# A change to a kernel

A Trainium2 kernel in raw Bass. Each change is traced through the code before it is run; then its result is given, and at the end why.

## The inputs

From the reference program:

~~~python
kernel_name = 'mk_adaln_d2_jaxref_r8_0e26ff'
~~~

The reference program's inputs, by name, type and shape:

~~~text
L0_attn_x: float32 [4, 1024, 128]
L0_attn_W_in: float32 [128, 512]
L0_attn_b_in: float32 [512]
L0_attn_conv_w: float32 [256, 1, 4]
L0_attn_conv_b: float32 [256]
L0_attn_A: float32 [256, 16]
L0_attn_C: float32 [256, 16]
L0_attn_Dp: float32 [256]
L0_attn_W_out: float32 [256, 128]
L0_attn_b_out: float32 [128]
L0_ffn_w_ln1: float32 [128]
L0_ffn_Wq: float32 [128, 1024]
L0_ffn_Wkva: float32 [128, 48]
L0_ffn_Wkvb: float32 [16, 512]
L0_ffn_Wo: float32 [1024, 128]
L0_ffn_w_ln2: float32 [128]
L0_ffn_Wgate: float32 [128, 8]
L0_ffn_expert_bias: float32 [8]
L0_ffn_Wg: float32 [8, 128, 64]
L0_ffn_Wu: float32 [8, 128, 64]
L0_ffn_Wd: float32 [8, 64, 128]
L0_ffn_sWg: float32 [1, 128, 64]
L0_ffn_sWu: float32 [1, 128, 64]
L0_ffn_sWd: float32 [1, 64, 128]
L0_c: float32 [4, 128]
L0_wmod: float32 [128, 768]
L1_attn_Wd_q_w: float32 [128, 64]
L1_attn_Wd_q_b: float32 [64]
L1_attn_Wu_q_w: float32 [64, 128]
L1_attn_Wu_q_b: float32 [128]
L1_attn_Wq_r_w: float32 [64, 128]
L1_attn_Wq_r_b: float32 [128]
L1_attn_Wk_r_w: float32 [128, 128]
L1_attn_Wk_r_b: float32 [128]
L1_attn_Wd_kv_w: float32 [128, 64]
L1_attn_Wd_kv_b: float32 [64]
L1_attn_Wu_k_w: float32 [64, 128]
L1_attn_Wu_k_b: float32 [128]
L1_attn_Wu_v_w: float32 [64, 128]
L1_attn_Wu_v_b: float32 [128]
L1_attn_Wo_w: float32 [128, 128]
L1_attn_Wo_b: float32 [128]
L1_ffn_Wr: float32 [128, 8]
L1_ffn_W1: float32 [8, 128, 512]
L1_ffn_b1: float32 [8, 512]
L1_ffn_W2: float32 [8, 512, 128]
L1_ffn_b2: float32 [8, 128]
L1_ffn_fw1: float32 [128, 512]
L1_ffn_fb1: float32 [512]
L1_ffn_fw2: float32 [512, 128]
L1_ffn_fb2: float32 [128]
L1_c: float32 [4, 128]
L1_wmod: float32 [128, 768]
~~~

## The kernel

This version passes the check below. Parts that the changes do not touch are left out, as marked.

~~~python
import numpy as np
from contextlib import ExitStack, contextmanager
import concourse.bass as bass
from concourse import mybir
F32 = mybir.dt.float32
BF16 = mybir.dt.bfloat16
ALU = mybir.AluOpType
ACT = mybir.ActivationFunctionType
AX = mybir.AxisListType
B, T, D = 4, 1024, 128
N = B * T
E = 256
NS = 16
H = 16
HG = 4
NG = H // HG
CH = 512
# ... lines 18 to 40 left out
def semaphore(nc, ctx, name):
    ctx.sems.append(nc.alloc_semaphore(name))
    return ctx.sems[-1]
def begin(nc, S, A):
    with stage(nc) as ctx:
        def sb(name, shape):
            return ctx.enter_context(nc.sbuf_tensor("b_" + name, shape, F32))
        def sem(name):
            return semaphore(nc, ctx, "b_" + name)
        cT, cs, wm = sb("cT", [D, 2, B]), sb("cs", [D, 2, B]), sb("wm", [D, 2, 6 * D])
        sign, mag = sb("sign", [D, B]), sb("mag", [D, B])
        xc, sq, rows = sb("xc", [D, N]), sb("sq", [D, N]), sb("rows", [D, 128])
# ... lines 53 to 60 left out
        def mod_cols(l):
            lo = (1 - l) * T
# ... lines 63 to 153 left out
def mean_rows(pe, S, ps, sq, b):
    for k in range(4):
        for c in range(2):
            h, q = 4 * (b // 2) + k, 2 * (b % 2) + c
            at = b * T + c * CH + k * 128
            last = pe.matmul(ps[32 * q:32 * q + 32, 0:128], S.mean_sel[:, h, :], sq[:, at:at + 128], start=(h == 0), stop=(h == 2 * B - 1))
    return last
def spread_rows(pe, S, ps, rows, pair):
    for k in range(4):
        for q in range(4):
            h, at = 4 * pair + k, pair * 2 * T + q * CH + k * 128
            last = pe.matmul(ps[:, at:at + 128], S.spread[32 * q:32 * q + 32, h, :], rows[32 * q:32 * q + 32, :], start=True, stop=True)
    return last
def layernorm(nc, S, l, kind, issue=None, absorb=False):
# ... lines 168 to 171 left out
        rows = ctx.enter_context(nc.sbuf_tensor(f"rows{l}{kind}", [D, 128], F32))
# ... lines 173 to 231 left out
def rmsnorm(nc, S, src, dst, weight, name, issue=None):
    with stage(nc) as ctx:
        sq = ctx.enter_context(nc.sbuf_tensor(f"sq_{name}", [D, N], F32))
        rows = ctx.enter_context(nc.sbuf_tensor(f"rows_{name}", [D, 128], F32))
        ps = ctx.enter_context(nc.psum_tensor(f"ps_{name}", [D, N], F32))
        squared, squared_dve, meansq, root, inverted, spread = [semaphore(nc, ctx, f"{name}_{x}") for x in
# ... lines 238 to 270 left out
def recurrent(nc, S, A):
    PAD = 3
    with ExitStack() as outer:
# ... lines 274 to 283 left out
        with stage(nc) as ctx:
            ROUNDS, TOLERANCE, STEPS, LOADS = 6, 1e-5, 64, 2 + 2 * 4 + 1
# ... lines 286 to 292 left out
            ps_last = ctx.enter_context(nc.psum_tensor("ps_last", [128, CH], F32))
            ps_y = [ps[1 + e // 2][:, (e % 2) * CH:(e % 2 + 1) * CH] for e in range(4)]
            ps_o = [ps[0][:, 0:CH], ps[0][:, CH:T], u[:, :], ps_last[:, :]]
            GROUP = [[(b, c) for c in range(2) for b in (odd, odd + 2)] for odd in range(2)]
            ORDER = (1, 0, 2, 3)
            loaded, padded, projected, evacuated, tapped, convolved, driven, stepped = [
                semaphore(nc, ctx, "ssm_" + x) for x in
                ("loaded", "padded", "projected", "evacuated", "tapped", "convolved", "driven", "stepped")]
            started, added, tanh_done, squared, residual, sloped, scanned, crossed, corrected = [
                semaphore(nc, ctx, "newton_" + x) for x in
# ... lines 303 to 305 left out
            read, skipped, gated_first, gated, out_ready, joined = [
                semaphore(nc, ctx, f"ssm_{x}") for x in ("read", "skipped", "gated_first", "gated", "out", "joined")]
            block = ctx.enter_context(nc.Block())
            @block.sync
            def _(sp):
# ... lines 311 to 313 left out
                for j in range(4):
                    for odd in range(2):
                        lo = 32 * j + NS * odd
# ... lines 317 to 523 left out
    def sb(name, shape):
        return ctx.enter_context(nc.sbuf_tensor("l_" + name, shape, F32))
# ... lines 526 to 532 left out
    W.count = 12
# ... lines 534 to 547 left out
def latent_scores(nc, S, A, xn):
    R, M, KT, NGR = 16, 17, T // 128, B * NG
    NQ, NOB, NB, PR, NFIRST = 3, 4, 3, 6, 6
    STEPS = [(c, kt, max(c * CH, kt * 128), (c + 1) * CH - max(c * CH, kt * 128)) for c in range(2) for kt in range(4 * c + 4)]
    NI = len(STEPS)
    FIRST = sum(s[0] == 0 for s in STEPS)
    DIAGONAL = [i for i, (c, kt, q0, _) in enumerate(STEPS) if q0 == kt * 128]
    ND = len(DIAGONAL)
    NORM_AT = FIRST
# ... lines 557 to 569 left out
    def beside_units(n):
# ... lines 571 to 573 left out
        at = {i: [] for i in range(0, NI, 2)}
# ... lines 575 to 588 left out
    units = [("q", 0, p, 0) for p in range(2)] + max_units(0, (0,))
# ... lines 590 to 593 left out
    TURN_FROM, SCORES_FROM = FIRST_HALF + 2, FIRST_HALF + 5
# ... lines 595 to 599 left out
    units = units[:SCORES_FROM]
# ... lines 601 to 603 left out
        for k, (key, _) in enumerate(places):
# ... lines 605 to 634 left out
    tiles = 0
# ... lines 636 to 655 left out
    with stage(nc) as ctx:
        def sb(name, shape, dt=F32):
            return ctx.enter_context(nc.sbuf_tensor("l_" + name, shape, dt))
        def sem(name):
            return semaphore(nc, ctx, "l_" + name)
        W = S.latent
        Wq, Wk, Wl, Wvo, cos, sin, one_row, mask = W.Wq, W.Wk, W.Wl, W.Wvo, W.cos, W.sin, W.one_row, W.mask
        Q = [sb(f"Q{i}", [128, 2, 2, CH]) for i in range(NQ)]
        Qh = [sb(f"Qh{i}", [128, 2, T], BF16) for i in range(2)]
        Ql = [sb(f"Ql{i}", [128, 2, T], BF16) for i in range(2)]
        K = [sb(f"K{i}", [128, T]) for i in range(2)]
        Kh = [sb(f"Kh{i}", [128, T], BF16) for i in range(2)]
        Kl = [sb(f"Kl{i}", [128, T], BF16) for i in range(2)]
        V = [sb(f"V{i}", [128, KT, M]) for i in range(B)]
        P = [sb(f"P{i}", [128, 2, CH]) for i in range(PR - 2)] + [W.early[:, k * 2 * CH:(k + 1) * 2 * CH].rearrange("p (a c) -> p a c", a=2) for k in range(2)]
# ... lines 671 to 677 left out
        m_half, m_neg = sb("m_half", [128, 2, 2, 2, KT]), [sb(f"m_neg{c}", [128, 2, 2, KT // 2]) for c in range(2)]
# ... lines 679 to 681 left out
        ps_o = ctx.enter_context(nc.psum_tensor("l_ps_o", [128, CH], F32))
        rows = sb("rows", [128, 128])
# ... lines 684 to 689 left out
        st_ready, consumed, selected, pv_done = sem("st_ready"), sem("consumed"), sem("selected"), sem("pv_done")
        m_ready, m_landed = sem("m_ready"), [sem("m_landed0"), sem("m_landed1")]
        m_turned = sem("m_turned")
        o_kept, sums_stored, flat_loaded, inverted = sem("o_kept"), sem("sums_stored"), sem("flat_loaded"), sem("inverted")
# ... lines 694 to 706 left out
        def _(sp):
# ... lines 708 to 720 left out
            def spread_sums(n):
# ... lines 722 to 731 left out
                at = 64 * (n % 2)
# ... lines 733 to 743 left out
        def _(pe):
            def tile(k):
                return ps_t[:, k % NB, :]
            def emit(u):
# ... lines 748 to 752 left out
                if kind == "max":
                    _, n, qt, p, lo, w = unit
# ... lines 755 to 796 left out
            def scores(n, i, p):
                c, kt, q0, w = STEPS[i]
# ... lines 799 to 809 left out
            def values(n, i):
                c, kt, q0, w = STEPS[i]
                pe.wait_ge(consumed, slot["s", n, i, 1] + 1)
                if i in DIAGONAL:
                    pe.wait_ge(selected, 2 * (n * ND + DIAGONAL.index(i) + 1))
                if kt == 0 and (n or i):
                    pe.wait_ge(o_kept, 2 * n + c)
                if i == 0 and n % NG == 0:
                    pe.wait_ge(tile_freed, v_tile[n // NG] + 1)
                final = i + 1 == NI or STEPS[i + 1][0] != c
                for j in range(HG):
                    last = pe.matmul(ps_o[32 * j:32 * j + M, q0 - c * CH:CH], V[n // NG][:, kt, :],
                                     P[(2 * (n * NI + i) + j // 2) % PR][:, j % 2, 0:w], start=(kt == 0), stop=final)
                last.then_inc(pv_done, 1)
# ... lines 824 to 840 left out
            def square_sums(b):
# ... lines 842 to 845 left out
                for k in range(4):
                    for c in range(2):
                        h, q, at = 4 * (b // 2) + k, 2 * (b % 2) + c, c * CH + k * 128
# ... lines 849 to 885 left out
            at = SCORES_FROM
# ... lines 887 to 963 left out
        def _(pool):
# ... lines 965 to 978 left out
            def part(u):
                if units[u][0] not in ("q", "k"):
                    return
                whole, high, low = place(u)
                pool.wait_ge(halved, turn_of[units[u]] + 1)
                pool.tensor_tensor(low, whole, high, ALU.subtract).then_inc(split, 1)
            def norm(w, c):
                cols, hi = slice(c * CH, (c + 1) * CH), 128 if w < 2 * B - 1 else 64
# ... lines 987 to 1009 left out
        def _(dve):
# ... lines 1011 to 1024 left out
            def take(u):
# ... lines 1026 to 1028 left out
                if kind == "max":
                    _, n, qt, p, lo, w = unit
# ... lines 1031 to 1041 left out
                if kind == "v":
                    dve.tensor_copy(V[x][:, :, 1:M], ps[:, 0:KT * R].rearrange("q (k r) -> q k r", r=R)).then_inc(tile_freed, 1)
# ... lines 1044 to 1057 left out
            def settle(h):
                tiles = slice(h % 2 * KT // 2, (h % 2 + 1) * KT // 2)
                dve.wait_ge(tile_freed, reduced_by[h])
                if h >= 2:
                    dve.wait_ge(m_turned, h - 1)
                dve.tensor_tensor(m_neg[h % 2][:, :, :, :], m_half[:, 0, :, :, tiles], m_half[:, 1, :, :, tiles], ALU.min).then_inc(m_ready, 1)
            def invert(n):
                dve.wait_ge(flat_loaded, 16 * (n + 1))
                dve.reciprocal(flat[n % 2][:, :], flat[n % 2][:, :]).then_inc(inverted, 1)
            def part_first(r):
                u = [u for u in range(len(units)) if turn_of.get(units[u]) == r][0]
                whole, high, low = place(u)
                dve.wait_ge(halved, r + 1)
                dve.tensor_tensor(low, whole, high, ALU.subtract).then_inc(split_first, 1)
            def divide_last(c):
                n, cols = NGR - 1, slice(c * CH, (c + 1) * CH)
# ... lines 1074 to 1083 left out
            ends = {t: x for x, t in reduced_by.items()}
            for u in range(len(units)):
                for n in range(1, NGR - 1):
                    if u == (3 * phase_from[n] + phase_from[n + 1]) // 4:
                        invert(n - 1)
# ... lines 1089 to 1094 left out
                if units[u][0] == "max" and tile_of[u] + 2 in ends:
                    settle(ends[tile_of[u] + 2])
            invert(NGR - 2)
# ... lines 1098 to 1101 left out
def head_weights(nc, ctx, S, A):
    def sb(name, shape):
        return ctx.enter_context(nc.sbuf_tensor("h_" + name, shape, F32))
# ... lines 1105 to 1109 left out
    W.count = 14
# ... lines 1111 to 1116 left out
    sp.dma_start(W.Wo[:, :, :], A["WoG1"].rearrange("p (g d) -> p g d", g=2)).then_inc(W.loaded, 16)
def head_attention(nc, S, A):
    M, KT, NGR, MP = 9, T // 128, B * NG, 3
    QP, KP = (0, 0, 0, 1, 1, 2), (0, 1, 2, 0, 1, 0)
# ... lines 1121 to 1127 stand in the diff
    for b in range(1, B):
        for k, (x, c) in enumerate(PROJECT):
            AT[(b - 1) * NG + k // 4, (1, 3, 9, 11)[k % 4]] = (x, b, c)
            SKIP.add(((b - 1) * NG + k // 4, (5, 7, 13, 15)[k % 4]))
    for b in range(B - 1):
        SKIP |= {((b + 1) * NG + g, i) for g in (2, 3) for i in (5,)}
# ... lines 1134 to 1140 stand in the diff
            if i in TURNS and 2 * n + 1 + TURNS.index(i) < 2 * NGR:
                order.append(("turn", 2 * n + 1 + TURNS.index(i)))
            order += [("s", n, i, p) for p in range(2)]
            if (n, i) in AT:
                order.append(AT[n, i])
    item = {x: k for k, x in enumerate(order)}
    sums1 = nc.dram_tensor("sums1", [NGR, 128, T], F32).ap()
    inv1 = nc.dram_tensor("inverse_sums1", [NGR, HG, T], F32).ap()
    with stage(nc) as ctx:
        def sb(name, shape, dt=F32):
            return ctx.enter_context(nc.sbuf_tensor("h_" + name, shape, dt))
        def sem(name):
            return semaphore(nc, ctx, "h_" + name)
        W = S.head
        Wd, bd, Wk, Wo, bv = W.Wd, W.bd, W.Wk, W.Wo, W.bv
        G = S.heads
        ct, a_, Q, K, V, loads = G.ct, G.a, G.Q, G.K, G.V, G.loads
        bo = sb("bo", [D, B])
        P = [sb(f"P{i}", [128, 2, CH]) for i in range(PR)]
        o = [sb(f"o{i}", [128, T]) for i in range(NOB)]
        packed = [sb(f"packed{i}", [128, T]) for i in range(2)]
        inv = [sb(f"inv{i}", [128, T]) for i in range(2)]
# ... lines 1163 to 1169 stand in the diff
        m_row = [sb(f"m_row{c}", [HG * MP * KT // 2, 128], BF16) for c in range(2)]
        ps_st = [ctx.enter_context(nc.psum_tensor(f"h_ps_st{i}", [128, 2, CH], F32)) for i in range(2)]
        ps_max = ctx.enter_context(nc.psum_tensor("h_ps_max", [128, NB, CH], F32))
        ps_o = ctx.enter_context(nc.psum_tensor("h_ps_o", [128, CH], F32))
        cleared, bias_made, bias_read = sem("cleared"), sem("bias_made"), sem("bias_read")
        st_ready, consumed, pv_done, queries_made = sem("st_ready"), sem("consumed"), sem("pv_done"), sem("queries_made")
# ... lines 1176 to 1181 stand in the diff
        inv_stored, inv_loaded, normed, joined = sem("inv_stored"), sem("inv_loaded"), sem("normed"), sem("joined")
        o_packed = sem("o_packed")
        ln_made, ln_moved, ln_squared, ln_rows, ln_root, ln_inverted, ln_spread, ln_scaled, joined_last, ln_squared_early = [
            sem(x) for x in ("ln_made", "ln_moved", "ln_squared", "ln_rows", "ln_root", "ln_inverted", "ln_spread", "ln_scaled", "joined_last", "ln_squared_early")]
        LN_AT = {KT - 3: (0, 0), KT - 1: (0, 1), KT + 2: (1, 0), KT + 4: (1, 1)}
        ln_sq = [o[0][:, :], o[1][:, :]] + [P[k][:, :, :].rearrange("p a c -> p (a c)") for k in range(2)]
        ln_whole = [ps_st[k][:, :, :].rearrange("p a c -> p (a c)") for k in range(2)]
        ln_beside = ps_max[:, 1:3, :].rearrange("p a c -> p (a c)")
        block = ctx.enter_context(nc.Block())
        @block.sync
        def _(sp):
            def load(n):
                if n >= NBUF:
                    sp.wait_ge(pv_done, (n - NBUF + 1) * NI)
                load_part(sp, S, n, 1)
                load_part(sp, S, n, 0)
            def place_maxima(n, c):
                sp.wait_ge(consumed, item["turn", 2 * n + c] + 1)
                for j in range(HG):
                    lo, count = 64 * (j % 2) + D6, MP * KT // 2
                    sp.dma_start(Q[n % NBUF][lo:lo + MP, j // 2, c * CH:(c + 1) * CH].rearrange("x (k c) -> x k c", c=128),
                                 m_row[c][j * count:(j + 1) * count, :]).then_inc(m_landed[c], 16)
            def fetch_sums(n):
                sp.wait_ge(o_kept, 2 * n + 2)
# ... lines 1206 to 1210 left out
            def spread_sums(n):
# ... lines 1212 to 1214 left out
                if n >= 2 * NG:
                    sp.wait_ge(normed, 2 * (n // NG - 1))
                    sp.wait_ge(consumed, item["out", n // NG - 2, 1] + 1)
                if n:
                    sp.wait_ge(o_packed, 16 * n)
                at = 32 * (n % NG)
                sp.dma_start(inv[n // NG % 2][at:at + 32, :], inv1[n].unsqueeze(1).broadcast_to([HG, 8, T])).then_inc(inv_loaded, 16)
                sp.dma_start(packed[n // NG % 2][at:at + 32, :], sums1[n].rearrange("(j r) t -> j r t", r=32)[:, 0:8, :]).then_inc(o_packed, 16)
            place_maxima(0, 0)
            for n in range(NGR):
# ... lines 1225 to 1227 left out
                if n % NG < 2 and n // NG + 1 < B:
                    sp.wait_ge(consumed, item[("ka", "x")[n % NG], n // NG + 1, 1] + 1)
# ... lines 1230 to 1243 left out
                elif NGR - 5 < n < NGR - 1:
# ... lines 1245 to 1247 left out
        def _(pe):
            def free_slot(x):
                if x >= 2:
                    pe.wait_ge(consumed, x - 1)
                return ps_st[x % 2]
            def product(key):
                kind, b, c = key
                to = free_slot(item[key])[:, :, :].rearrange("p a c -> p (a c)")
# ... lines 1256 to 1259 left out
                elif kind == "ka":
                    last = pe.matmul(to[:, 0:CH], Wk[:, :], S.hT[:, batch(b, c)], start=True, stop=True)
                elif kind == "x":
                    pe.wait_ge(consumed, item["ct", b, c] + 1)
# ... lines 1264 to 1266 left out
                last.then_inc(st_ready, 1)
            def output(key):
                _, b, c = key
# ... lines 1270 to 1286 stand in the diff
                pe.transpose(to[0:HG * MP * KT // 2, 0, 0:64].bitcast(BF16), m_parts[h % 2][:, :, :, :].rearrange("p j x k -> p (j x k)"),
                             S.ident_bf[:, :]).then_inc(m_turned, 1)
            def scores(n, i, p):
                c, kt = i // KT, i % KT
                to = free_slot(item["s", n, i, p])
                if kt == 0 and p == 0:
                    pe.wait_ge(m_landed[c], 16 * HG * (n + 1))
                for a in range(2):
                    rows = slice(64 * a, 64 * a + D6 + MP)
# ... lines 1296 to 1310 stand in the diff
                if kind == "center":
                    last = center_batch(pe, S, to, b, (half,))
                elif kind == "rows":
                    pe.wait_ge(squared, b - 1)
                    last = batch_rows(pe, S, to, sq[b % 2], pieces)
                else:
                    pe.wait_ge(row_inverted, b - 1)
                    last = batch_spread(pe, S, to, rows[b % 2], pieces)
                if half:
                    last.then_inc(st_ready, 1)
            def idle_products(count):
                for _ in range(count):
                    pe.matmul(ps_o[:, 0:128], S.ident[:, :], W.cos[:, 0:128], start=True, stop=True)
# ... lines 1324 to 1330 stand in the diff
                  .then_inc(spread_last, 1)
            def out_last(c, last):
                cols = slice(c * CH, (c + 1) * CH)
                if last:
                    pe.wait_ge(normed_last, 2 * (c + 1))
                    pe.matmul(ps_max[:, 1 + c, :], Wo[:, 1, :], o[(NGR - 1) % NOB][:, cols], start=False, stop=True).then_inc(out_made, 1)
                else:
                    pe.wait_ge(normed, 2 * B)
                    pe.matmul(ps_max[:, 1 + c, :], Wo[0:96, 0, :], packed[(B - 1) % 2][0:96, cols], start=True, stop=False)
            def ln_center(to, b, c):
                pe.matmul(to, S.center[:, :], S.xT[:, batch(b, c)], start=True, stop=True).then_inc(ln_made, 1)
            def ln_center_early(b, c):
                k = 2 * b + c
# ... lines 1344 to 1350 stand in the diff
                q, h = 2 * (b % 2) + c, 4 * (b // 2)
                for k in range(4):
                    last = pe.matmul(to[32 * q:32 * q + 32, 0:128], S.mean_sel[:, h + k, :], ln_sq[b][:, c * CH + k * 128:c * CH + (k + 1) * 128],
                                     start=(start and k == 0), stop=(stop and k == 3))
                return last
            def ln_spread_rows(to, b):
                for k in range(4):
                    for c in range(2):
                        q, h = 2 * (b % 2) + c, 4 * (b // 2) + k
                        last = pe.matmul(to[:, c * CH + k * 128:c * CH + (k + 1) * 128], S.spread[32 * q:32 * q + 32, h, :],
                                         rows[b // 3][32 * q:32 * q + 32, :], start=True, stop=True)
# ... lines 1362 to 1402 stand in the diff
                    elif key:
                        product(key)
                        next_maxima()
                    if n == NGR - 1 and i == KT + 1:
                        spread_last_sums(0)
                    if n == NGR - 1 and i == NI - 3:
                        out_last(0, False)
# ... lines 1410 to 1416 stand in the diff
            pe.wait_ge(joined, 2 * (B - 1))
            pe.wait_ge(consumed, len(order))
            for c in range(2):
# ... lines 1420 to 1422 left out
            pe.wait_ge(o_kept, 2 * NGR)
            pe.wait_ge(ln_squared_early, 4)
            for c in range(2):
                ln_mean_rows(ps_o, 0, c, True, False)
            out_last(1, True)
            for c in range(2):
                ln_mean_rows(ps_o, 1, c, True, True)
# ... lines 1430 to 1432 left out
            ln_mean_rows(ps_o, 2, 0, False, True)
            ln_mean_rows(ps_o, 2, 1, False, True).then_inc(ln_rows, 1)
            pe.wait_ge(normed_last, 4)
            pe.wait_ge(ln_squared, 2)
            ln_mean_rows(ps_max[:, 0, :], 3, 0, True, True)
            pe.wait_ge(ln_squared, 3)
            ln_mean_rows(ps_max[:, 0, :], 3, 1, True, True).then_inc(ln_rows, 1)
# ... lines 1440 to 1448 left out
        def _(act):
            def evict(key):
                kind, b, c = key
                x, cols = item[key], slice(c * CH, (c + 1) * CH)
# ... lines 1453 to 1456 left out
                if kind == "ct":
                    act.activation(ct[:, cols], ps[:, 0:CH], ACT.Identity, bias=bd[:, 0:1]).then_inc(consumed, 1)
                elif kind == "ka":
                    act.activation(a_[1][:, cols], ps[:, 0:CH], ACT.Identity, bias=S.vec("Wk_r_b")).then_inc(consumed, 1)
                elif kind == "x":
                    move_keys_queries(act, S, ps, c, consumed)
                elif kind == "y":
                    act.wait_ge(queries_made, 2 * (b - 1) + c + 1)
                    move_values_queries(act, S, ps, b, c, consumed)
                else:
                    if b:
                        act.wait_ge(joined, 2 * b)
                    act.activation(moved[:, cols], ps[:, 0:CH], ACT.Identity, bias=bo[:, b:b + 1], scale=S.mod[:, 1, 2, b:b + 1]).then_inc(consumed, 1)
            def turned(h):
                act.wait_ge(m_turned, h + 1)
                if h >= 2:
                    act.wait_ge(m_landed[h % 2], 16 * HG * (h // 2))
                act.activation(m_row[h % 2][:, :], ps_st[item["turn", h] % 2][0:HG * MP * KT // 2, 0, 0:64].bitcast(BF16), ACT.Identity)\
                   .then_inc(consumed, 1)
            def keep(n, c):
                act.wait_ge(pv_done, n * NI + (c + 1) * KT)
                if n >= NOB:
                    act.wait_ge(sums_stored, 16 * (n - NOB + 1))
                act.activation(o[n % NOB][:, c * CH:(c + 1) * CH], ps_o[:, :], ACT.Identity).then_inc(o_kept, 1)
# ... lines 1481 to 1487 left out
            act.wait_ge(W.loaded, 16 * W.count)
            for kind, b in NORM:
                ps = ps_st[item[kind, b] % 2][:, :, :].rearrange("p a c -> p (a c)")
                if kind == "spread":
                    act.wait_ge(consumed, item[kind, b] + 1)
                    act.activation(S.hT[:, batch(b)], S.hT[:, batch(b)], ACT.Identity, bias=S.mod[:, 1, 0, b:b + 1]).then_inc(shifted, 1)
                    continue
                act.wait_ge(st_ready, item[kind, b] + 1)
                if kind == "center":
                    act.activation(xc[b % 2][:, :], ps, ACT.Identity).then_inc(consumed, 1)
# ... lines 1498 to 1532 left out
            act.activation(rows[0][:, :], ps_o[:, 0:128], ACT.Sqrt, bias=S.eps[:, 0:1]).then_inc(ln_root, 1)
            act.wait_ge(ln_rows, 2)
            act.activation(rows[1][64:128, :], ps_max[64:128, 0, 0:128], ACT.Sqrt, bias=S.eps[64:128, 0:1]).then_inc(ln_root, 1)
# ... lines 1536 to 1539 left out
        def _(pool):
            def norm(b, c):
                cols, hi = slice(c * CH, (c + 1) * CH), 128 if b < B - 1 else 96
                groups = hi // 32 + NG * b
                pool.wait_ge(inv_loaded, 16 * groups)
                pool.wait_ge(o_packed, 16 * groups)
                pool.tensor_tensor(packed[b % 2][0:hi, cols], packed[b % 2][0:hi, cols], inv[b % 2][0:hi, cols], ALU.mult).then_inc(normed, 1)
            def join(b):
                for c in range(2):
                    pool.wait_ge(consumed, item["out", b, c] + 1)
                    pool.tensor_tensor(S.xT[:, batch(b, c)], S.xT[:, batch(b, c)], moved[:, c * CH:(c + 1) * CH], ALU.add)\
                        .then_inc(joined, 1)
            def split(h):
                neg, rest, part = m_neg[h % 2], m_rest[h % 2], m_parts[h % 2]
                pool.wait_ge(m_made, h + 1)
# ... lines 1555 to 1564 left out
            for n in range(NGR):
# ... lines 1566 to 1576 left out
                if n % NG == 1 and b < B:
                    pool.wait_ge(consumed, item["x", b, 1] + 1)
# ... lines 1579 to 1581 left out
                if n % NG == 1 and b < B:
                    mix_turn(pool, S, b, 0, mixed, (b - 1) * MIX)
                    pool.wait_ge(consumed, item["y", b, 1] + 1)
# ... lines 1585 to 1587 left out
        def _(dve):
            dve.wait_ge(W.loaded, 16 * W.count)
            dve.wait_ge(bias_made, 1)
            dve.tensor_tensor(bo[:, 0:1], ps_o[:, 0:1], S.vec("Wo_b"), ALU.add).then_inc(bias_read, 1)
            dve.wait_ge(bias_read, 1)
            dve.memset(ps_o[:, :], 0.0).then_inc(cleared, 1)
            dve.tensor_scalar(bo[:, :], S.mod[:, 1, 2, :], bo[:, 0:1], None, ALU.mult).then_inc(bias_read, 1)
            def invert(n):
                dve.wait_ge(flat_loaded, 16 * (n + 1))
                dve.reciprocal(flat[n % 2][:, :], flat[n % 2][:, :]).then_inc(inverted, 1)
            def normalise(kind, b):
                if kind == "rows":
                    dve.wait_ge(consumed, item[kind, b] + 1)
                    dve.reciprocal(rows[b % 2][0:64, :], rows[b % 2][0:64, :]).then_inc(row_inverted, 1)
                elif kind == "spread":
                    dve.wait_ge(st_ready, item[kind, b] + 1)
                    dve.scalar_tensor_tensor(out=S.hT[:, batch(b)], in0=xc[b % 2][:, :], scalar=S.mod[:, 1, 1, b:b + 1],
# ... lines 1605 to 1615 stand in the diff
                if c == 0:
                    dve.wait_ge(normed, 2 * (B - 1))
                dve.reciprocal(inv[B % 2][:, cols], ps_max[:, 0, :]).then_inc(normed_last, 1)
                dve.wait_ge(normed_last, 2 * c + 1)
# ... lines 1620 to 1623 left out
            def ln_move(b, c):
# ... lines 1625 to 1627 left out
                dve.tensor_copy(S.hT[:, batch(b, c)], ps_max[:, 2, :]).then_inc(ln_moved, 1)
                dve.wait_ge(ln_moved, 2 * b + c + 1)
                dve.tensor_tensor(ln_sq[b][:, c * CH:(c + 1) * CH], S.hT[:, batch(b, c)], S.hT[:, batch(b, c)], ALU.mult).then_inc(ln_squared_early, 1)
            def ln_scale(k, b, ps):
# ... lines 1632 to 1651 stand in the diff
            divide_last(0)
            for c in range(2):
                ln_move(1, c)
# ... lines 1655 to 1664 left out
            for k, (b, ps) in enumerate(((0, ln_whole[0]), (1, ln_beside), (3, ln_whole[1]), (2, ln_whole[0]))):
                ln_scale(k, b, ps)
CAP = 320
NT = N // 128
X = 8
def route_weights(nc, ctx, S):
# ... lines 1671 to 1673 left out
    W.count = 5
# ... lines 1675 to 1681 left out
def route(nc, S, A, src, comb):
    name = "r0_"
    with stage(nc) as ctx:
        def sb(n, shape, dt=F32):
            return ctx.enter_context(nc.sbuf_tensor(name + n, shape, dt))
        def sem(n):
            return semaphore(nc, ctx, name + n)
# ... lines 1689 to 1711 left out
        def _(pool):
# ... lines 1713 to 1715 left out
            pool.wait_ge(GW.loaded, 16 * GW.count)
            pool.tensor_copy(GW.pick_b[:, :, :], GW.pick[:, :, :])
        @block.tensor
        def _(pe):
            pe.wait_ge(loaded, 16 * W.count)
# ... lines 1721 to 1806 left out
def head_state(nc, ctx, S):
    def sb(name, shape, dt=F32):
        return ctx.enter_context(nc.sbuf_tensor("h_" + name, shape, dt))
    G = S.heads = State()
    G.KT, G.NBUF, G.MIX = T // 128, 4, 16
# ... lines 1812 to 1816 left out
    G.Q = [sb(f"Q{i}", [128, 2, T], BF16) for i in range(G.NBUF)]
    G.K = [sb(f"K{i}", [128, 2, T], BF16) for i in range(G.NBUF)]
    G.V = [sb(f"V{i}", [128, G.KT, H, 9]) for i in range(2)]
    G.ones_set, G.q_stored, G.k_stored = [semaphore(nc, ctx, "h_" + x) for x in ("ones_set", "q_stored", "k_stored")]
    G.loads = [semaphore(nc, ctx, f"h_loads{i}") for i in range(G.NBUF)]
    G.swapped = [semaphore(nc, ctx, f"h_swapped{i}") for i in range(2)]
    G.q1 = nc.dram_tensor("q1_parts", [B, 6, 128, T], BF16).ap()
    G.k1 = nc.dram_tensor("k1_parts", [B, 6, 128, T], BF16).ap()
def swap_rows(eng, S, u):
    G = S.heads
    for k in range(4):
        eng.dma_start(G.b[u][k:128:4, :], G.a[u][k ^ 2:128:4, :]).then_inc(G.swapped[u], 16)
def mix_turn(eng, S, b, u, done, base):
    G, W = S.heads, S.head
    a, t = G.a[u], G.b[u]
    at = base + (1 - u) * (G.MIX // 2)
# ... lines 1833 to 1837 left out
def mix_split(eng, S, b, u, done, base):
    G = S.heads
    a, w, parts = G.a[u], G.u[u], G.parts[u]
    at = base + (1 - u) * (G.MIX // 2)
# ... lines 1842 to 1853 left out
def keep_parts(eng, S, b, u, done, count):
    G = S.heads
    eng.wait_ge(done, count)
    to, parts, at = (G.q1, G.k1)[u][b], G.parts[u], 0
# ... lines 1858 to 1861 left out
def load_part(eng, S, n, u):
    G = S.heads
# ... lines 1864 to 1870 left out
    G, W, cols = S.heads, S.head, slice(c * CH, (c + 1) * CH)
# ... lines 1872 to 1874 left out
    G, W, cols = S.heads, S.head, slice(c * CH, (c + 1) * CH)
    pe.matmul(ps[:, CH:2 * CH], W.Wu[:, 1, :], G.ct[0:64, cols], start=True, stop=True).then_inc(queries_made, 1)
    for t in range(4):
        last = pe.matmul(ps[:, t * 128:(t + 1) * 128], G.ct[64:128, c * CH + t * 128:c * CH + (t + 1) * 128], W.Wkv[64:128, 1, :],
                         start=True, stop=True)
    return last
def move_keys_queries(act, S, ps, c, freed):
    G, cols = S.heads, slice(c * CH, (c + 1) * CH)
# ... lines 1883 to 1885 left out
    G, cols = S.heads, slice(c * CH, (c + 1) * CH)
    act.activation(G.V[b % 2][:, c * 4:c * 4 + 4, :, 0:8], ps[:, 0:CH].rearrange("p (k h d) -> p k h d", h=H, d=8), ACT.Identity)
    act.activation(G.u[0][:, cols], ps[:, CH:2 * CH], ACT.Identity, bias=S.vec("Wu_q_b")).then_inc(freed, 1)
def center_batch(pe, S, ps, b, halves=range(2)):
    for c in halves:
        last = pe.matmul(ps[:, c * CH:(c + 1) * CH], S.center[:, :], S.xT[:, batch(b, c)], start=True, stop=True)
    return last
def batch_rows(pe, S, ps, sq, pieces=range(4)):
# ... lines 1894 to 1898 left out
def batch_spread(pe, S, ps, rows, pieces=range(4)):
# ... lines 1900 to 1904 left out
def gated_weights(nc, ctx, S):
    NP = X // 2
    def sb(name, shape, dt=F32):
        return ctx.enter_context(nc.sbuf_tensor("g_" + name, shape, dt))
# ... lines 1909 to 1914 left out
    W.count = 6
# ... lines 1916 to 1923 left out
def gated_experts(nc, S, A, xn, comb):
    NC = N // CH
    NP = X // 2
    STEPS = NC * NP
    W, G, HW = S.gated, S.heads, S.head
    shift, scale = 0, 1
    guests = []
    for b in range(2):
        at = (2 * b + 2) * NP
# ... lines 1933 to 1938 left out
    for at, x, b in guests:
        calls.setdefault(at, []).append((x, b))
    with stage(nc) as ctx:
        def sb(name, shape, dt=F32):
            return ctx.enter_context(nc.sbuf_tensor("g_" + name, shape, dt))
        def sem(name):
            return semaphore(nc, ctx, "g_" + name)
        def psum(name, count=2):
            return [ctx.enter_context(nc.psum_tensor(f"g_{name}{i}", [128, CH], F32)) for i in range(count)]
        act_g, prod = [[sb(f"{x}{i}", [128, CH]) for i in range(2)] for x in ("act", "prod")]
        xc, sq, rows = sb("xc", [D, T]), sb("sq", [D, T]), sb("rows", [D, 128])
        ps_g, ps_u, ps_w, ps_o = psum("ps_g"), psum("ps_u"), psum("ps_w", 1)[0], psum("ps_o", 1)[0]
# ... lines 1951 to 2092 left out
        def _(dve):
# ... lines 2094 to 2113 left out
            def invert(b):
                dve.wait_ge(guest_freed, index["rows", b] + 1)
                dve.reciprocal(rows[0:64, :], rows[0:64, :]).then_inc(inverted, 1)
# ... lines 2117 to 2135 left out
    S.y_rows = nc.dram_tensor("y_rows", [2 * N + X * CAP, D], F32).ap()
    S.zero = ctx.enter_context(nc.sbuf_tensor("zero", [128, T], F32))
    S.rows_cleared, S.zero_set = semaphore(nc, ctx, "rows_cleared"), semaphore(nc, ctx, "zero_set")
    S.rows_count = 2 * N // T
# ... lines 2140 to 2144 left out
    def sb(name, shape):
        return ctx.enter_context(nc.sbuf_tensor("c_" + name, shape, F32))
# ... lines 2147 to 2162 left out
def capacity_experts(nc, S, A):
    F, NC, KN = 4, N // CH, 2 * NT
    SLOTS = X * CAP
    ST, NBLK, NV, NEARLY = SLOTS // 128, 8, 5, 6
    I32 = mybir.dt.int32
    TILES = [[j for j in range(ST) if max(j * 128, e * CAP) < min(j * 128 + 128, e * CAP + CAP) and j * 128 + 127 >= e * CAP
              and (j * 128 >= e * CAP or e == 0)] for e in range(X)]
    PIECES = [[(j, max(0, e * CAP - j * 128), min(128, e * CAP + CAP - j * 128))
               for j in range(ST) if max(j * 128, e * CAP) < min(j * 128 + 128, e * CAP + CAP)] for e in range(X)]
    ITEMS = [("fb", c) for c in range(NEARLY)] + [("e", e) for e in range(X)] + [("fb", c) for c in range(NEARLY, NC)]
    item = {x: k for k, x in enumerate(ITEMS)}
    x_rows = nc.dram_tensor("x_rows", [N, D], F32).ap()
    f_mask = nc.dram_tensor("f_mask", [1, N], BF16).ap()
    with stage(nc) as ctx:
        def sb(name, shape, dt=F32):
            return ctx.enter_context(nc.sbuf_tensor("c_" + name, shape, dt))
        def psum(name):
            return ctx.enter_context(nc.psum_tensor("c_" + name, [128, CH], F32))
        def sem(name):
            return semaphore(nc, ctx, "c_" + name)
# ... lines 2183 to 2187 left out
        rows = sb("rows", [128, NT * D])
        G = rows[:, 0:ST * D].rearrange("p (j d) -> p j d", d=D)
# ... lines 2190 to 2198 left out
        elig, count, over, slot = [sb(x, [128, X, NT]) for x in ("elig", "count", "over", "slot")]
        base, s, rest = sb("base", [128, X]), sb("s", [128, 2, NT]), sb("rest", [128, 2, NT])
        s_int, j_int, p_int = [sb(x, [128, KN], I32) for x in ("s_int", "j_int", "p_int")]
        j_b, p_b, hot_j, V = sb("j_b", [128, KN], BF16), sb("p_b", [128, KN], BF16), sb("hot_j", [128, KN, ST], BF16), sb("V", [128, NV, KN], BF16)
# ... lines 2203 to 2220 left out
        paired = [sem("paired_by_pool"), sem("paired_by_dve")]
# ... lines 2222 to 2228 left out
        def _(sp):
# ... lines 2230 to 2237 left out
            for c in range(NC):
                for k in range(2):
                    lo = k * N + c * CH
# ... lines 2241 to 2246 left out
        def _(pe):
# ... lines 2248 to 2254 left out
            def up(k, half):
# ... lines 2256 to 2260 left out
                else:
                    if half == 0:
                        pe.wait_ge(x_kept, x + 1)
                    lo = (x * CAP) % (10 * 128)
# ... lines 2265 to 2296 left out
            def invert(q):
                if q == 0:
                    pe.wait_ge(rows_kept, NT // 4)
                    pe.wait_ge(weighted, NV - 2)
                pe.wait_ge(hot_made, q + 1)
                for m in range(q * KN // NBLK, (q + 1) * KN // NBLK):
                    last = pe.matmul(ps_t[0][:, 0:NV * ST], hot_p[:, m, :], J[:, m, :, :].rearrange("p v j -> p (v j)"), start=(m == 0), stop=(m == KN - 1))
                last.then_inc(inverted, 1)
# ... lines 2305 to 2436 left out
        def _(dve):
# ... lines 2438 to 2520 left out
            def keep_x(e):
                lo = (TILES[e][0] * 128) % (10 * 128)
# ... lines 2523 to 2567 left out
    S = State()
    with ExitStack() as ctx:
        S.xT = ctx.enter_context(nc.sbuf_tensor("xT_sb", [D, N], F32))
        S.hT = ctx.enter_context(nc.sbuf_tensor("hT", [D, N], F32))
        S.vecs = ctx.enter_context(nc.sbuf_tensor("vecs_sb", [D, NVEC], F32))
        S.mod = ctx.enter_context(nc.sbuf_tensor("mod", [D, 2, 6, B], F32))
        S.mean = ctx.enter_context(nc.sbuf_tensor("mean_mat", [D, D], F32))
        S.mean_sel = ctx.enter_context(nc.sbuf_tensor("mean_sel_sb", [D, 8, 32], F32))
        S.spread = ctx.enter_context(nc.sbuf_tensor("spread_sb", [D, 8, D], F32))
        S.ident = ctx.enter_context(nc.sbuf_tensor("ident_sb", [D, D], F32))
        S.ident_bf = ctx.enter_context(nc.sbuf_tensor("ident_bf", [D, D], BF16))
        S.center = ctx.enter_context(nc.sbuf_tensor("center_mat", [D, D], F32))
        S.eps = ctx.enter_context(nc.sbuf_tensor("eps", [D, 1], F32))
# ... lines 2581 to 2607 left out
def layout(i):
# ... lines 2609 to 2613 left out
        return np.concatenate(a, axis=-1).astype(np.float32)
    def paired(a):
# ... lines 2616 to 2652 left out
def constants():
# ... lines 2654 to 2659 left out
    def paired(a):
# ... lines 2661 to 2694 left out
~~~

## The check

Each version is built for the chip and then run in the instruction-level simulator with its race detector on. The run must end, and the outputs must be finite and agree with the reference within bounds. A version can fail by a data race, a semaphore race, a deadlock, NaN or inf, wrong values, a read of memory that it has not written, or a refusal by the build. The simulator fills memory that was never written with NaN and refuses most reads of bytes that still belong to an earlier tile. The race detector takes semaphore waits and drains, with what follows from them, as order. Queue order serves between TensorE's matmuls and transposes, except in the row-tile case below; on another engine it does not order a compute instruction's write after an earlier compute instruction's read, whatever the distance. It also counts as data races, when nothing orders them, two engines on one PSUM bank and 32-partition quadrant, reads included; two matmuls from different row tiles of one tiling mode into one bank and quadrant; and two Pool instructions in which different Q7 cores both read or both write the same 16 partitions, the cores being counted from each operand's start partition. A wait on an engine's compute instruction covers its earlier compute instructions. Most reads of SBUF or PSUM bytes last written under another tensor's name are refused, padding included.

## Change 1, to the kernel above

~~~diff
--- before.py
+++ after.py
@@ -1121,7 +1121,9 @@
     D6 = 8 * len(QP)
     NI, NPAIR = 2 * KT, KT * HG
     HALF = NPAIR // 2
-    LEAD, TURNS, INVERT_AT = 8, (6, 14), 8
+    WIDE, PIECES, UNITS = 3 * CH // 2, 4 * NPAIR, -(-4 * NPAIR * NGR // 3)
+    LEAD, TURNS, INVERT_AT = 32, (6, 14), 8
+    BEAT = ((0, 1, 2), (0, 2, 3), (0, 2))
     NB, PR, NBUF, NOB, NLOAD, MIX = 3, 4, 4, 4, 4, 16
     PROJECT = [(x, c) for x in ("ka", "ct", "x", "y") for c in range(2)]
     AT, SKIP = {}, set()
@@ -1134,7 +1136,10 @@
         AT[(b + 1) * NG + 2, 2] = ("out", b, 0)
         AT[(b + 1) * NG + 3, 2] = ("out", b, 1)
     NORM = [(x, b) for x in ("center", "rows", "spread") for b in (2, 3)]
-    NORM_AT = {2 * k: x for k, x in enumerate(NORM)}
+    NORM_AT = {k + k // 3: (NORM[k // 2], k % 2) for k in range(2 * len(NORM))}
+    NORM_AFTER = {k + 2: x for k, (x, half) in NORM_AT.items() if half}
+    def unit_of(piece):
+        return piece // 3
     order = NORM + [("turn", 0)]
     for n in range(NGR):
         for i in range(NI):
@@ -1163,7 +1168,8 @@
         xc, sq, rows = o[NOB - 2:], inv, [sb(f"rows{b}", [D, 128]) for b in range(2)]
         flat = [sb(f"flat{i}", [128, HG * T // 128]) for i in range(2)]
         moved = sb("moved", [D, T])
-        m_half = sb("m_half", [128, 2, HG, KT])
+        m_pieces = sb("m_pieces", [128, 3 * PIECES])
+        m_pairs = sb("m_pairs", [128, PIECES // 4])
         m_neg = [sb(f"m_neg{c}", [128, HG, KT // 2]) for c in range(2)]
         m_rest = [sb(f"m_rest{c}", [128, HG, KT // 2]) for c in range(2)]
         m_parts = [sb(f"m_parts{c}", [128, HG, MP, KT // 2], BF16) for c in range(2)]
@@ -1176,6 +1182,7 @@
         mixed, squared, row_inverted, shifted = [sem(x) for x in ("mixed", "squared", "row_inverted", "shifted")]
         max_ready, reduced, m_made, m_chain, m_split, m_turned = [
             sem(x) for x in ("max_ready", "reduced", "m_made", "m_chain", "m_split", "m_turned")]
+        paired = sem("paired")
         spread_last, normed_last, out_made, moved_last = [sem(x) for x in ("spread_last", "normed_last", "out_made", "moved_last")]
         m_landed = [sem("m_landed0"), sem("m_landed1")]
         o_kept, sums_stored, flat_loaded, inverted = sem("o_kept"), sem("sums_stored"), sem("flat_loaded"), sem("inverted")
@@ -1270,17 +1277,26 @@
                 to = free_slot(item[key])
                 pe.wait_ge(normed, 2 * (b + 1))
                 pe.matmul(to[:, 0, :], Wo[:, 0, :], packed[b % 2][:, c * CH:(c + 1) * CH], start=True, stop=True).then_inc(st_ready, 1)
-            def maxima(n, u):
+            def maximum(t, lo, hi):
+                n, u, a = t // (2 * NPAIR), t // 2 % NPAIR, t % 2
                 if u == 0:
                     pe.wait_ge(loads[n % NBUF], 16 * NLOAD * (n // NBUF + 1))
-                qt, p, lo = u // 4, (u // 2) % 2, (u % 2) * CH
-                t = 2 * (n * NPAIR + u)
-                if t + 2 > NB:
-                    pe.wait_ge(reduced, t + 2 - NB)
-                for a in range(2):
-                    rows = slice(64 * a, 64 * a + D6)
-                    pe.matmul(ps_max[:, (t + a) % NB, :], Q[n % NBUF][rows, p, qt * 128:(qt + 1) * 128],
-                              K[n % NBUF][rows, p, lo:lo + CH], start=True, stop=True).then_inc(max_ready, 1)
+                qt, p, at = u // 4, (u // 2) % 2, (u % 2) * CH
+                rows = slice(64 * a, 64 * a + D6)
+                pe.matmul(ps_max[:, t % NB, lo:hi], Q[n % NBUF][rows, p, qt * 128:(qt + 1) * 128],
+                          K[n % NBUF][rows, p, at + lo:at + hi], start=True, stop=True).then_inc(max_ready, 1)
+            def maxima(k):
+                if k >= 2:
+                    pe.wait_ge(reduced, k - 1)
+                t = 3 * k // 2
+                if k == UNITS - 1:
+                    maximum(t, 0, CH)
+                elif k % 2 == 0:
+                    maximum(t + 1, 0, CH // 2)
+                    maximum(t, 0, CH)
+                else:
+                    maximum(t, CH // 2, CH)
+                    maximum(t + 1, 0, CH)
             def turn(h):
                 to = free_slot(item["turn", h])
                 pe.wait_ge(m_split, h + 1)
@@ -1296,15 +1312,17 @@
                     last = pe.matmul(to[:, a, :], K[n % NBUF][rows, p, kt * 128:(kt + 1) * 128],
                                      Q[n % NBUF][rows, p, c * CH:(c + 1) * CH], start=True, stop=True)
                 last.then_inc(st_ready, 1)
-            def values(n, i):
-                kt, b, g = i % KT, n // NG, n % NG
-                pe.wait_ge(consumed, item["s", n, i, 1] + 1)
-                if kt == 0 and (n or i):
-                    pe.wait_ge(o_kept, 2 * n + i // KT)
+            def values(n, i, side):
+                kt, b, g, cols = i % KT, n // NG, n % NG, slice(side * CH // 2, (side + 1) * CH // 2)
+                if side == 0:
+                    pe.wait_ge(consumed, item["s", n, i, 1] + 1)
+                    if kt == 0 and (n or i):
+                        pe.wait_ge(o_kept, 2 * n + i // KT)
                 for j in range(HG):
-                    last = pe.matmul(ps_o[32 * j:32 * j + M, :], V[b % 2][:, kt, g * HG + j, :],
-                                     P[(2 * (n * NI + i) + j // 2) % PR][:, j % 2, :], start=(kt == 0), stop=(kt == KT - 1))
-                last.then_inc(pv_done, 1)
+                    last = pe.matmul(ps_o[32 * j:32 * j + M, cols], V[b % 2][:, kt, g * HG + j, :],
+                                     P[(2 * (n * NI + i) + j // 2) % PR][:, j % 2, cols], start=(kt == 0), stop=(kt == KT - 1))
+                if side:
+                    last.then_inc(pv_done, 1)
             def normalise(kind, b, half):
                 to = free_slot(item[kind, b])[:, :, :].rearrange("p a c -> p (a c)")
                 pieces = range(2 * half, 2 * half + 2)
@@ -1324,7 +1342,7 @@
             def spread_last_sums(c):
                 pe.wait_ge(o_kept, 2 * (NGR - 1) + c + 1)
                 if c == 0:
-                    pe.wait_ge(reduced, 2 * NPAIR * NGR)
+                    pe.wait_ge(reduced, UNITS)
                 else:
                     pe.wait_ge(normed_last, 2)
                 pe.matmul(ps_max[:, 0, :], W.sums[:, :], o[(NGR - 1) % NOB][:, c * CH:(c + 1) * CH], start=True, stop=True)\
@@ -1344,7 +1362,7 @@
                 if k:
                     pe.wait_ge(ln_moved, k)
                 else:
-                    pe.wait_ge(reduced, 2 * NPAIR * NGR)
+                    pe.wait_ge(reduced, UNITS)
                     pe.wait_ge(joined, 2 * (B - 2))
                 ln_center(ps_max[:, 2, :], b, c)
             def ln_mean_rows(to, b, c, start, stop):
@@ -1362,41 +1380,44 @@
                 last.then_inc(ln_spread, 1)
             pe.wait_ge(W.loaded, 16 * W.count)
             pe.matmul(ps_o[:, 0:1], Wo[:, 0, :], bv[:, 0:1], start=True, stop=True).then_inc(bias_made, 1)
-            for u in range(HALF):
-                maxima(0, u)
-                if u == 0:
+            for k in range(unit_of(2 * PIECES // 4 - 1) + 1):
+                maxima(k)
+                if k == 0:
                     pe.wait_ge(cleared, 1)
-                if u in NORM_AT:
-                    normalise(*NORM_AT[u], 0)
-                elif u - 1 in NORM_AT:
-                    normalise(*NORM_AT[u - 1], 1)
+                if k in NORM_AT:
+                    normalise(*NORM_AT[k][0], NORM_AT[k][1])
                 else:
                     idle_products(2)
             idle_products(12)
             turn(0)
-            for u in range(HALF, HALF + LEAD):
-                maxima(0, u)
+            for k in range(unit_of(2 * PIECES // 4 - 1) + 1, LEAD):
+                maxima(k)
                 idle_products(2)
-            pairs = iter(range(HALF + LEAD, NGR * NPAIR))
+            units = iter(range(LEAD, UNITS))
             def next_maxima():
-                v = next(pairs, None)
-                if v is not None:
-                    maxima(v // NPAIR, v % NPAIR)
+                k = next(units, None)
+                if k is not None:
+                    maxima(k)
             for n in range(NGR):
                 for i in range(NI):
                     if i in TURNS and 2 * n + 1 + TURNS.index(i) < 2 * NGR:
                         turn(2 * n + 1 + TURNS.index(i))
                     key = AT.get((n, i))
-                    follows = (n, i - 1) in AT
+                    beat = BEAT[(n * NI + i) % 3]
                     scores(n, i, 0)
-                    if follows:
+                    if 0 in beat or (n, i - 1) in AT:
                         next_maxima()
                     scores(n, i, 1)
-                    if not follows and (n, i) not in SKIP:
+                    if 1 in beat:
                         next_maxima()
                     if n + i:
-                        values(n if i else n - 1, (i - 1) % NI)
-                    next_maxima()
+                        values(n if i else n - 1, (i - 1) % NI, 0)
+                    if (2 in beat or key) and (n, i) not in SKIP:
+                        next_maxima()
+                    if n + i:
+                        values(n if i else n - 1, (i - 1) % NI, 1)
+                    if 3 in beat or key:
+                        next_maxima()
                     if key and key[0] == "out":
                         output(key)
                         next_maxima()
@@ -1410,7 +1431,8 @@
                         out_last(0, True)
                     if n == NGR - 1 and i in LN_AT:
                         ln_center_early(*LN_AT[i])
-            values(NGR - 1, NI - 1)
+            for side in range(2):
+                values(NGR - 1, NI - 1, side)
             pe.wait_ge(ln_moved, 4)
             out_last(1, False)
             spread_last_sums(1)
@@ -1605,11 +1627,16 @@
                                              in1=ps_st[item[kind, b] % 2][:, :, :].rearrange("p a c -> p (a c)"),
                                              op0=ALU.mult, op1=ALU.mult).then_inc(consumed, 1)
             def settle(n, c):
-                h, tiles = 2 * n + c, slice(c * KT // 2, (c + 1) * KT // 2)
-                dve.wait_ge(reduced, 2 * NPAIR * n + 2 * HALF * (c + 1))
+                h, at = 2 * n + c, PIECES * (n % 3) + PIECES // 2 * c
+                dve.wait_ge(reduced, unit_of(PIECES * n + PIECES // 2 * (c + 1) - 1) + 1)
+                dve.tensor_tensor(m_pairs[:, :], m_pieces[:, at:at + PIECES // 2:2], m_pieces[:, at + 1:at + PIECES // 2:2], ALU.min).then_inc(paired, 1)
                 if h >= 2:
                     dve.wait_ge(m_split, h - 1)
-                dve.tensor_tensor(m_neg[c][:, :, :], m_half[:, 0, :, tiles], m_half[:, 1, :, tiles], ALU.min).then_inc(m_made, 1)
+                dve.wait_ge(paired, h + 1)
+                pairs = m_pairs[:, :].rearrange("x (k p s a) -> x p a k s", k=KT // 2, p=2, s=2)
+                for p in range(2):
+                    last = dve.tensor_tensor(m_neg[c][:, 2 * p:2 * p + 2, :], pairs[:, p, :, :, 0], pairs[:, p, :, :, 1], ALU.min)
+                last.then_inc(m_made, 1)
             def divide_last(c):
                 n, cols = NGR - 1, slice(c * CH, (c + 1) * CH)
                 dve.wait_ge(spread_last, c + 1)
@@ -1632,20 +1659,21 @@
                 dve.wait_ge(ln_spread, k + 1)
                 dve.scalar_tensor_tensor(out=S.hT[:, batch(b)], in0=S.hT[:, batch(b)], scalar=S.mod[:, 1, 4, b:b + 1],
                                          in1=ps, op0=ALU.mult, op1=ALU.mult).then_inc(ln_scaled, 1)
-            for n in range(NGR):
-                for u in range(NPAIR):
-                    qt, p, half = u // 4, (u // 2) % 2, u % 2
-                    if n >= 2 and u == INVERT_AT:
-                        invert(n - 2)
-                    for a in range(2):
-                        t = 2 * (n * NPAIR + u) + a
-                        dve.wait_ge(max_ready, t + 1)
-                        dve.tensor_reduce(m_half[:, half, 2 * p + a, qt:qt + 1], ps_max[:, t % NB, :], AX.X, ALU.max, negate=True)\
-                           .then_inc(reduced, 1)
-                    if n == 0 and u - 3 in NORM_AT:
-                        normalise(*NORM_AT[u - 3])
-                    if u % HALF == HALF - 1:
-                        settle(n, u // HALF)
+            whole = ps_max[:, :, :].rearrange("p x c -> p (x c)")
+            for k in range(UNITS):
+                lo, count = 3 * k, min(3, PIECES * NGR - 3 * k)
+                dve.wait_ge(max_ready, min(2 * k + 2, 2 * UNITS - 1))
+                dve.tensor_reduce(m_pieces[:, lo % (3 * PIECES):lo % (3 * PIECES) + count],
+                                  whole[:, k % 2 * WIDE:k % 2 * WIDE + count * CH // 2].rearrange("p (x c) -> p x c", x=count),
+                                  AX.X, ALU.max, negate=True).then_inc(reduced, 1)
+                if k in NORM_AFTER:
+                    normalise(*NORM_AFTER[k])
+                for h in range(2 * NGR):
+                    if k == unit_of(PIECES * h // 2 + PIECES // 2 - 1):
+                        settle(h // 2, h % 2)
+                for m in range(2, NGR):
+                    if k == unit_of(PIECES * m) + INVERT_AT:
+                        invert(m - 2)
             invert(NGR - 2)
             for c in range(2):
                 ln_move(0, c)
~~~

### Trace

1. The hunks in diff order.
- Constants: WIDE = 768, PIECES = 128, UNITS = ceil(2048/3) = 683, LEAD 8 to 32, new BEAT.
- NORM_AT is respaced; NORM_AFTER and `unit_of` are added.
- `m_half` becomes `m_pieces` [128,384] and `m_pairs` [128,32].
- New semaphore `paired`.
- PE `maxima` now emits units of 768 columns in `ps_max` (three banks); `max_ready` rises by 2 per unit, `reduced` by 1.
- PE `values` is split into two 256-column sides of `ps_o`.
- `spread_last_sums` and `ln_center_early` wait for `reduced` >= UNITS.
- The PE main loop is repaced by units and BEAT.
- DVE `settle` goes through `m_pairs`.
- The DVE main loop does one reduce per unit, over `whole`.

2. Sizes. KT = 8, NPAIR = 32, NGR = 16, NI = 16. A group has 64 tiles of 512 columns, so 128 pieces of 256. All 16 groups have 2048 pieces. 682 units of three plus one of two make 2048, which agrees with 683. SBUF grows by 1536 + 128 - 256 bytes = 1408 bytes per partition, a small growth.

3. Does the unit geometry agree between PE and DVE? Unit 0: t = 0, so tile 1 columns 0:256 go to bank 1 and tile 0 goes to bank 0. DVE reads `whole[:, 0:768]`, which is bank 0 plus the left of bank 1. Unit 1: t = 1, right half of tile 1 in bank 1, then tile 2 in bank 2. DVE reads 768:1536, the same bytes. Unit 2: t = 3, bank 0, with tile 4 left in bank 1. Unit 341, odd: t = 511, 511 % 3 = 1, right half, then tile 512 in bank 2. Unit 682: t = 1023, bank 0, count = 2, 512 columns. The data map closes.

4. Counts on `max_ready`. Unit k ends at 2k+2; the last unit has one matmul, so the total is 1365 = 2*683 - 1, which is what `min(2 * k + 2, 2 * UNITS - 1)` gives. DVE therefore starts reducing unit k only once all its matmuls are done.

5. What keeps PE from writing bank 1 while DVE reads bank 1? The only guard in `maxima` is `if k >= 2: pe.wait_ge(reduced, k - 1)`. It covers reductions 0..k-2 and leaves out k-1. For unit 1 there is no wait at all.
- DVE reduce 0 waits for `max_ready` >= 2 and reads bank 0 and columns 0:256 of bank 1, all 128 partitions.
- PE unit 1 opens with `maximum(t, CH // 2, CH)`, t = 1: it writes columns 256:512 of bank 1, all 128 partitions, and takes `max_ready` to 3.

The bytes are disjoint, but bank and quadrants are shared. The Trainium skill's PSUM page states that the guard must be by bank and quadrant, because disjoint columns of one bank still collide.

6. Could another wait order that pair? Between `maxima(0)` and `maxima(1)` PE runs `pe.wait_ge(cleared, 1)` and `normalise(center, 2, 0)`. `cleared` comes from the DVE memset, which precedes reduce 0 on the DVE queue, so it says nothing of reduce 0's end. `free_slot(0)` waits for nothing. The centre branch has no wait of its own before its matmul. In the other direction, reduce 0's threshold of 2 is met by unit 0 alone, so it does not wait for the third matmul. The pair stays unordered.

7. A middle trip, k = 40. Reduce 40 reads bank 0 and bank 1 left after `max_ready` >= 82. `maxima(41)` waits for `reduced` >= 40, which is reductions 0..39, then writes bank 1 right. The same overlap holds. For k = 42, the guard is `reduced` >= 41, while reduce 41 may still be reading bank 1 right as PE writes bank 1 left. The overlap thus recurs on every boundary. Writing bank 1 first in each even unit relies on timing for these boundaries, not on a wait.

8. Do the matmuls themselves meet across row tiles? Even t uses rows 0:48, odd t uses rows 64:112. Unit 1 writes tile 1 (rows 64) into bank 1. Unit 2 opens with tile 4 (rows 0) into bank 1 after `reduced` >= 1, which covers unit 0 only. That pair comes from two row tiles into one bank and quadrant, with PE queue order alone between them. The PSUM page names that as needing synchronisation too. A second fault of the same class.

9. `settle` indices. Piece within a group is 4u + 2a + half. The stride-2 slices from `at` and `at + 1` give 32 values each, indexed 2u + a, with u = 4qt + 2p + s. The rearrange `(k p s a)` with k=4, p=2, s=2, a=2 matches. `pairs[:, p, :, :, 0]` is [128, a, k], as is `m_neg[c][:, 2*p:2*p+2, :]`. All operands are fp32 in SBUF. The `paired` wait of h + 1 orders the read of `m_pairs`.

10. Reuse of `m_pairs`: settle h+1 rewrites it after waiting for a later `reduced` value, whose reduce follows the `m_neg` reads on DVE, so that wait covers them. `m_pieces` cycles over three groups: the write for group 3 follows the `paired` waits of group 0. `reduced` in settle(0,0) is `unit_of(63) + 1` = 22, so the reads come after the writes.

11. Norm pacing. NORM_AT keys are 0,1,2,4,5,6,8,9,10,12,13,14, all under the 22 units of the first loop. Rows 2 finishes at unit 6, and DVE takes it after unit 8; spread 2 starts on PE at unit 10, whose maxima need `reduced` >= 9, already reachable. No cycle is visible. turn(0) needs unit 21, and PE has emitted it.

12. Later pacing: turn(1) at (0,6) needs unit 42. 32 units plus six steps of 3,3,2 give 48 emitted. BEAT supplies about 42.67 per group, the rate needed. SKIP and AT shift it slightly; no deadlock was established.

13. `values` sides: both write `ps_o` in PE order, column tiles apart, with start at kt == 0 for each side. Side 1's start clears written-bits over the entire bank and quadrant, including side 0's columns. Side 0's next matmul (kt = 1, start False) would then find its bits clear and overwrite, losing the kt = 0 partial sum. The PSUM page warns of precisely this: two open groups in one bank and quadrant cannot both use the clearing flag. By that page, that is a wrong-values fault.

14. Ranking. The unordered access of bank 1 (steps 5 to 8) occurs at units 0 and 1, before any `values`, and no wait closes it on any schedule. The race detector should therefore report a data race first; the lost partial sums of step 13 come later.

Verdict before the run: it fails with a data race (chance of passing: 4 in 100).

### Result

The version failed with a data race.

~~~text
PsumBankConflict: PSUM bank conflict (core 0): PE WRITE(h_ps_max) and the earlier DVE READ(h_ps_max) both use PSUM bank 5, partitions 0-31, and nothing orders them: the earlier instruction is DVE instruction #1777 and engine PE is only synchronized with DVE instructions through #1775.
Prior Instruction I-24166 : DVE TensorReduce wait:S[h_max_ready]>=2 out=[dt.float32@h_m_pieces_set:[[384, 128], [1, 3]]] in=[dt.float32@h_ps_max_set:[[1536, 128], [256, 3], [1, 256]]] op=AluOpType.max axis=AxisListType.X negate=True  update:S[h_reduced]++1
Current Instruction I-15480 :  PE Matmult wait:S[h_loads0]>=64 out=[dt.float32@h_ps_max_set+768:[[1536, 128], [1, 256]]] in=[dt.bfloat16@h_K0_set+131328:[[2048, 48], [1, 256]], dt.bfloat16@h_Q0_set+131072:[[2048, 48], [1, 128]]] start_tensor_calc=True stop_tensor_calc=True tile_size=(64, 128) tile_position=(64, 0)  update:S[h_max_ready]++1
~~~

## Trying a fix

Step 5 found it: the message's PE write at offset 768 is unit 1's right half of bank 1, and the DVE read of 3 x 256 columns is reduce 0. The bank 1 half needs `reduced` >= k. Step 13's second start flag is mended too.

~~~diff
--- before.py
+++ after.py
@@ -1141,4 +1141,8 @@
     def unit_of(piece):
         return piece // 3
+    def issued(step):
+        return LEAD + sum(len(BEAT[s % 3]) - (divmod(s, NI) in SKIP) + (divmod(s, NI) in AT) * (1 + (3 not in BEAT[s % 3]))
+                          for s in range(step))
+    INVERT_AFTER = {issued((m - 1) * NI + INVERT_AT - 1) - 1: m - 2 for m in range(2, NGR)}
     order = NORM + [("turn", 0)]
     for n in range(NGR):
@@ -1289,13 +1293,14 @@
                 if k >= 2:
                     pe.wait_ge(reduced, k - 1)
-                t = 3 * k // 2
+                t, odd = 3 * k // 2, k % 2
+                maximum(t + odd, 0, CH)
                 if k == UNITS - 1:
-                    maximum(t, 0, CH)
-                elif k % 2 == 0:
+                    return
+                if k:
+                    pe.wait_ge(reduced, k)
+                if odd:
+                    maximum(t, CH // 2, CH)
+                else:
                     maximum(t + 1, 0, CH // 2)
-                    maximum(t, 0, CH)
-                else:
-                    maximum(t, CH // 2, CH)
-                    maximum(t + 1, 0, CH)
             def turn(h):
                 to = free_slot(item["turn", h])
@@ -1315,4 +1320,8 @@
             def values(n, i, side):
                 kt, b, g, cols = i % KT, n // NG, n % NG, slice(side * CH // 2, (side + 1) * CH // 2)
+                if kt == 0:
+                    if side:
+                        return
+                    cols = slice(0, CH)
                 if side == 0:
                     pe.wait_ge(consumed, item["s", n, i, 1] + 1)
@@ -1322,5 +1331,5 @@
                     last = pe.matmul(ps_o[32 * j:32 * j + M, cols], V[b % 2][:, kt, g * HG + j, :],
                                      P[(2 * (n * NI + i) + j // 2) % PR][:, j % 2, cols], start=(kt == 0), stop=(kt == KT - 1))
-                if side:
+                if side or kt == 0:
                     last.then_inc(pv_done, 1)
             def normalise(kind, b, half):
@@ -1672,7 +1681,6 @@
                     if k == unit_of(PIECES * h // 2 + PIECES // 2 - 1):
                         settle(h // 2, h % 2)
-                for m in range(2, NGR):
-                    if k == unit_of(PIECES * m) + INVERT_AT:
-                        invert(m - 2)
+                if k in INVERT_AFTER:
+                    invert(INVERT_AFTER[k])
             invert(NGR - 2)
             for c in range(2):
~~~

The private bank is written first; bank 1 waits for reduce k-1, which also parts the row tiles. A full-width first product keeps every partial sum. The tighter wait would deadlock at group 11: unit 522 needs reduce 521, queued behind `invert(10)`, which needs group 10's last values. `INVERT_AFTER` therefore follows the issued units to step 7. Left-out queue orders remain the main risk, likely a deadlock if anything. Chance of passing: 77 in 100.

The patched version stopped with an error in the simulator.

~~~text
RuntimeError: I-15939: start=False matmul into h_ps_o outside an open accumulation group in that PSUM bank (none started, already stopped, or the data belongs to another group): missing start=True?
~~~

### A second try, on top of the first

The run no longer reports the bank conflict; the first try's split of `values` fell short. The message refuses a start=False product into `h_ps_o` outside an open group. Its number names no line, so this is recounted. With kt = 0 at full width, the group opens in each quadrant of the bank. At kt = KT - 1 side 0 carries `stop=(kt == KT - 1)` and closes it; side 1 then comes with start=False to a group "already stopped". The change's split gave the stop flag to both sides, and the first try left that. The latent `values` shows that narrower columns may continue a group and that one narrow last product may stop it. So only side 1 may stop here. The kt = 0 return and the `pv_done` counts stay.

~~~diff
--- before.py
+++ after.py
@@ -1330,5 +1330,5 @@
                 for j in range(HG):
                     last = pe.matmul(ps_o[32 * j:32 * j + M, cols], V[b % 2][:, kt, g * HG + j, :],
-                                     P[(2 * (n * NI + i) + j // 2) % PR][:, j % 2, cols], start=(kt == 0), stop=(kt == KT - 1))
+                                     P[(2 * (n * NI + i) + j // 2) % PR][:, j % 2, cols], start=(kt == 0), stop=(kt == KT - 1 and side == 1))
                 if side or kt == 0:
                     last.then_inc(pv_done, 1)
~~~

Each quadrant now has one start at kt = 0, twelve half-width continuations through kt = 6, one more at kt = 7 from side 0, and one stop from side 1. Nothing reads a group's sums in `ps_o` before its last `pv_done`, which side 1 raises. No count changes. What this stop hid may still show: the last groups' pacing, the moved inversions and the left-out queue orders, with a deadlock as the likeliest remaining fault. Chance of passing: 77 in 100.

The patched version passed the check.

The run bears out the patch as a whole (it was not run on a chip), which cures the bank conflict. It does not show step 13's lost sums or the inversion deadlock, which no run met. That forecast rests on left-out lines that raise `flat_loaded`, so `INVERT_AFTER` is not proven needed. Given up are the overlap of each later unit's bank 1 half with the preceding reduction, and the split at kt = 0.

## Why change 1 failed

The PSUM page's rule decides: one engine at a time per bank and quadrant, whichever bytes. Before the change each tile filled one bank, and `pe.wait_ge(reduced, t + 2 - NB)` covered that bank's last reader.

The second fault the runs showed is in the group flags: the check tracks an open accumulation group per bank and quadrant (`values` holds four open in `ps_o`), and only a group's last product may carry the stop. On a chip, by the same page, the stop has no effect, but a second start clears bits and loses sums. The second try's edit of the stop flag therefore only satisfies the check; what a chip would meet was mended in the first try.

A chip would be harmed when the read and the write overlap: the page gives `PSUM_COLLISION`, status 1004 and mostly wrong data for the reader (not run).

The trace in hindsight. The verdict was right; step 5 decided it, and step 6 excluded the other waits. The result settles that pair.

- Step 5, "For unit 1 there is no wait at all": `maximum` waits on `loads` because u = 0 for t = 1, and the message prints `S[h_loads0]>=64`. That wait says nothing of reduce 0.
- Step 7, "The same overlap holds" is sound for k = 40, but "recurs on every boundary" is not: unit 682 writes only bank 0, while reduce 681 reads banks 1 and 2.
- Step 13 follows the start flag but passes over the stop, which side 0 also carried at the last kt; the second run refused a product outside an open group.

Step 8's row-tile pair and step 13's lost partial sums follow from the code and the PSUM page (not run). The patched version has neither: tile 4 now follows the reduction covering tile 1, and the full-width product at kt = 0 leaves one clear per bank and quadrant.

To carry over. When a change packs PSUM reads or matmul outputs into pieces smaller than a bank, check each reuse wait by bank and quadrant instead of by bytes. Check also that no matmul clears the written-bits of a bank and quadrant while another product is still to be added to sums there, and, for the check, that no product continues a group after its stop.
